# A change to a kernel

A Trainium2 kernel in Tile. Each change is traced through the code before it is run; then its result is given, and at the end why.

## The inputs

From the reference program:

~~~python
kernel_name = 'mk_hybrid_d1_jaxref_r8_485be2'
~~~

The reference program's inputs, by name, type and shape:

~~~text
L0_attn_a_x: float32 [16, 256, 128]
L0_attn_a_w_qkv: float32 [128, 384]
L0_attn_a_w_out: float32 [128, 128]
L0_attn_a_head_scales: float32 [8]
L0_attn_b_Wq: float32 [128, 128]
L0_attn_b_Wk: float32 [128, 128]
L0_attn_b_Wv: float32 [128, 128]
L0_ffn_Wr: float32 [8, 128]
L0_ffn_br: float32 [8]
L0_ffn_W1: float32 [8, 512, 128]
L0_ffn_b1: float32 [8, 512]
L0_ffn_W2: float32 [8, 128, 512]
L0_ffn_b2: float32 [8, 128]
L0_ffn_gamma: float32 [128]
L0_ffn_beta: float32 [128]
~~~

## The kernel

This version passes the check below. Parts that the changes do not touch are left out, as marked.

~~~python
import math
from contextlib import ExitStack
import concourse.bass as bass
import concourse.tile as tile
from concourse import mybir
from concourse.masks import make_causal_mask, make_identity
from concourse._compat import with_exitstack
F32 = mybir.dt.float32
I32 = mybir.dt.int32
AF = mybir.ActivationFunctionType
ALU = mybir.AluOpType
AX = mybir.AxisListType
ENG = mybir.EngineType
PSUM = bass.MemoryType.PSUM
DRAM = bass.MemoryType.DRAM
P = 128
T = 256
NT = T // P
C = 128
HA, DA = 8, 16
# ... lines 21 to 27 stand in the diff
EPS = 1e-5
NEG = -1e30
LAG = {"a": 7, "b": 11}
def tiles_of(ct):
    return 2 * ct + E - 1
# ... lines 33 to 36 left out
C_LT = C_G + E
C_I = C_LT + E * E
C_N = C_I + NEM
@with_exitstack
def block_kernel(
    ctx: ExitStack,
    tc: tile.TileContext,
    x: bass.AP,
    wqT_a: bass.AP,
    wk_a: bass.AP,
    wv_a: bass.AP,
    wo_a: bass.AP,
    hs: bass.AP,
    wq_b: bass.AP,
    wk_b: bass.AP,
    wv_b: bass.AP,
    wr: bass.AP,
    br: bass.AP,
    we: bass.AP,
    gamma: bass.AP,
    beta: bass.AP,
    cst: bass.AP,
    out: bass.AP,
):
    nc = tc.nc
    NBE = x.shape[0] // T
    assert sum(CHUNKS) == NBE
    const = ctx.enter_context(tc.tile_pool(name="const", bufs=1))
    work = ctx.enter_context(tc.tile_pool(name="work", bufs=2))
# ... lines 66 to 73 stand in the diff
        before, open_ = pool_last
        if group is None or (open_ and open_[0][1] != group):
            before = [j for j, _ in open_] or before
            open_ = []
        for j in before:
            tc.add_manual_dep(i.ins, j.name, NOSYNC, reason="order of the source")
        if group is None:
            pool_last[:] = [[i.ins], []]
        else:
            pool_last[:] = [before, open_ + [(i.ins, group)]]
        return i
    xb = [const.tile([P, NT, C], F32, name=f"x{b}") for b in range(NBE)]
    def load_x(b):
        nc.sync.dma_start(
            out=xb[b], in_=x[b * T:(b + 1) * T, :].rearrange("(t p) c -> p t c", p=P)
        )
    def loaded(name, ap, eng=nc.sync):
        t = const.tile(list(ap.shape), F32, name=name)
# ... lines 92 to 97 left out
    wqk_a = const.tile([P, 2, C], F32, name="wqk_a")
# ... lines 99 to 105 left out
    br_sb = const.tile([P, E], F32, name="br_sb")
# ... lines 107 to 109 left out
    xs = [dpool.tile([tiles_of(NT * n) * P, C], F32, name=f"xs{i}") for i, n in enumerate(CHUNKS)]
    os = [dpool.tile([tiles_of(NT * n) * P, C], F32, name=f"os{i}") for i, n in enumerate(CHUNKS)]
    zero = const.tile([P, C], F32, name="zero")
    nc.vector.memset(zero, 0.0)
    for r in xs:
        nc.sync.dma_start(
            out=r.rearrange("(p j) c -> p j c", p=P),
            in_=zero.unsqueeze(1).to_broadcast([P, r.shape[0] // P, C]),
        )
    for b in range(8, NBE):
        load_x(b)
    gamma_sb = const.tile([P, C], F32, name="gamma_sb")
    nc.sync.dma_start(out=gamma_sb, in_=gamma.partition_broadcast(P))
    beta_sb = const.tile([P, C], F32, name="beta_sb")
    nc.sync.dma_start(out=beta_sb, in_=beta.partition_broadcast(P))
    wq_b_sb = loaded("wq_b_sb", wq_b)
    wqk_b = const.tile([P, 2, C], F32, name="wqk_b")
    nc.sync.dma_start(out=wqk_b[:, 1, :], in_=wk_b)
    wv_b_sb = loaded("wv_b_sb", wv_b)
    ident = const.tile([P, P], F32, name="ident")
    make_identity(nc, ident)
    cmask = const.tile([P, P], F32, name="cmask")
    make_causal_mask(nc, cmask, NEG)
    ones = const.tile([P, P], F32, name="ones")
    nc.gpsimd.memset(ones, 1.0)
    mhalf = const.tile([P, NT], F32, name="mhalf")
    nc.gpsimd.memset(mhalf, -0.5)
    mfold = const.tile([P, C], F32, name="mfold")
    nc.vector.scalar_tensor_tensor(
        out=mfold, in0=cst_sb[:, C_DD:C_DD + C], scalar=hs_sb[:, 0:1],
        in1=cst_sb[:, C_ID:C_ID + C], op0=ALU.mult, op1=ALU.add,
    )
    wq_ps = ps_mm.tile([P, C], F32, tag="mm", name="wq_ps")
    nc.tensor.matmul(wq_ps, lhsT=wqT_a_sb, rhs=mfold, start=True, stop=True)
# ... lines 144 to 169 stand in the diff
                ALU.subtract, ALU.mult,
            )
    def transposed(src, n):
        ps = ps_mm.tile([P, T], F32, tag="mm", name=f"tp_{n}")
        for t in range(NT):
            nc.tensor.transpose(ps[:, t * P:(t + 1) * P], src[:, t, :], ident)
        dst = work.tile([P, T], F32, tag="xT2", name=f"xT2_{n}", bufs=3)
        nc.scalar.copy(dst, ps)
        return dst
    class Unit:
        def __init__(self, kind, b):
            self.kind, self.b, self.n = kind, b, f"{kind}{b}"
            self.causal = kind == "a"
            self.nh, self.d = (HA, DA) if self.causal else (HB, DB)
            self.nq = self.nh // 4
# ... lines 185 to 204 stand in the diff
            wqk = wqk_a if self.causal else wqk_b
            ps = ps_mm.tile([P, 2, T], F32, tag="mm", name=f"pj_{self.n}")
            for w in range(2):
                nc.tensor.matmul(
                    ps[:, w, :], lhsT=wqk[:, w, :], rhs=self.xnT, start=True, stop=True
# ... lines 210 to 221 stand in the diff
            wv = wv_a_sb if self.causal else wv_b_sb
            for t in range(NT):
                nc.tensor.matmul(
                    ps[:, t, :], lhsT=self.xnT[:, t * P:(t + 1) * P], rhs=wv,
                    start=True, stop=True,
                )
            nc.scalar.copy(
                self.va[:, :, :, 0:self.d],
                ps.rearrange("p t (h d) -> p t h d", d=self.d),
            )
        def scores(self, k):
            quad, pair = divmod(k, 2)
            if k == 0:
# ... lines 235 to 241 stand in the diff
            for t, col, nk in blocks:
                def part(t=t, col=col, nk=nk):
                    for j in range(2):
                        r = 32 * (2 * pair + j)
                        nc.tensor.matmul(
                            ps[:, j, col:col + nk],
                            lhsT=qT[r:r + self.d, t * P:(t + 1) * P],
                            rhs=kT[r:r + self.d, 0:nk],
                            start=True, stop=True,
                        )
                parts.append(part)
            def after():
                heads = slice(2 * k, 2 * k + 2)
                if self.causal:
                    dg = ps.rearrange("p j (a k) -> p j a k", k=P)[:, :, 0:3:2, :]
                    nc.vector.tensor_tensor(
                        dg, dg,
                        cmask.unsqueeze(1).unsqueeze(1).to_broadcast([P, 2, 2, P]), ALU.add,
                    )
                    for t, col, nk in blocks:
                        nc.vector.tensor_reduce(
                            self.m[:, t, heads], ps[:, :, col:col + nk],
                            axis=AX.X, op=ALU.max, negate=True,
                        )
                else:
                    nc.vector.tensor_reduce(
                        self.m[:, :, heads].rearrange("p t j -> p j t"),
                        ps.rearrange("p j (t k) -> p j t k", k=T),
                        axis=AX.X, op=ALU.max, negate=True,
                    )
            return parts, after
        def shift(self):
            ps = ps_mm.tile([self.nh, T], F32, tag="mm", name=f"mt_{self.n}")
            for t in range(NT):
# ... lines 276 to 289 stand in the diff
            parts = []
            for t, col, q0 in blocks:
                def part(t=t, col=col, q0=q0):
                    for j in range(2):
                        r = 32 * (2 * pair + j)
                        nc.tensor.matmul(
                            ps[:, j, col:col + T - q0],
                            lhsT=kT[r:r + d1, t * P:(t + 1) * P],
                            rhs=qT[r:r + d1, q0:T],
                            start=True, stop=True,
                        )
                parts.append(part)
            def after():
                w = 2 * T - P if self.causal else 2 * T
                pT = work.tile([P, 2, 512], F32, tag="pT", name=f"pT_{self.n}_{k}", bufs=6)
                nc.scalar.activation(pT[:, :, 0:w], ps[:, :, 0:w], AF.Exp)
                if self.causal:
                    dg = pT.rearrange("p j (a k) -> p j a k", k=P)[:, :, 0:3:2, :]
                    pooled(nc.gpsimd.affine_select(
# ... lines 309 to 313 left out
        def weighted(self, qp):
            ps = ps_mm.tile([P, 2, T], F32, tag="mm", name=f"av_{self.n}_{qp}")
            for i in range(2):
                quad = 2 * qp + i
                for t in range(NT):
                    q0 = P if self.causal and t == 1 else 0
                    for j in range(4):
                        nc.tensor.matmul(
                            ps[32 * j:32 * j + 32, i, q0:T],
                            lhsT=self.va[:, t, quad * 4 + j, :],
                            rhs=self.pT[2 * quad + j // 2]
                            [:, j % 2, t * T:t * T + T - q0],
                            start=(t == 0), stop=(t == 1),
                        )
            av = work.tile([P, 2, T], F32, tag="avs", name=f"avs_{self.n}_{qp}", bufs=4)
            nc.scalar.copy(av, ps)
            self.avs[qp] = av
        def end_a(self):
            d = DA
            ps = ps_mm.tile([P, 2, 2, P], F32, tag="mm", name=f"ot_{self.n}")
# ... lines 334 to 348 left out
            pt = ps_mm.tile([P, T], F32, tag="mm", name=f"onp_{self.n}")
# ... lines 350 to 354 left out
        def end_a3(self):
            py = ps_mm.tile([P, 2, C], F32, tag="mm", name=f"y_{self.n}")
# ... lines 357 to 361 left out
            nc.vector.tensor_tensor(xb[self.b], py, xb[self.b], ALU.add)
        def end_b(self, t):
            d = DB
            if t == 0:
                self.on = work.tile([P, 2, C], F32, tag="on", name=f"on_{self.n}")
            ps = ps_mm.tile([P, 4, P], F32, tag="mm", name=f"ot_{self.n}_{t}")
            for quad in range(4):
                nc.tensor.transpose(
                    ps[:, quad, :], self.avs[quad // 2][:, quad % 2, t * P:(t + 1) * P], ident
                )
            pv = ps.rearrange("p q (j s) -> p (q j) s", s=32)
            rec = small.tile([P, HB], F32, tag="rec", name=f"rec_{self.n}_{t}")
            nc.vector.reciprocal(rec, pv[:, :, d])
            nc.vector.tensor_tensor(
                self.on[:, t, :].rearrange("p (h d) -> p h d", d=d), pv[:, :, 0:d],
                rec.unsqueeze(2).to_broadcast([P, HB, d]), ALU.mult,
            )
            if t == 1:
                pooled(nc.gpsimd.tensor_tensor(xb[self.b], self.on, xb[self.b], ALU.add))
    class Chunk:
        def __init__(self, layer, c):
            self.layer, self.c, self.n = layer, c, f"{layer}{c}"
            self.b0 = sum(CHUNKS[:c])
            self.nb = CHUNKS[c]
            self.ct = NT * self.nb
            self.ne = tiles_of(self.ct)
            self.nbt = (self.ne + TB - 1) // TB
            self.xs, self.os = xs[c], os[c]
            self.tgt, self.tgtT = {}, {}
# ... lines 391 to 399 stand in the diff
            if self.lg is None:
                self.lg = small.tile(
                    [P, self.ct, E], F32, tag="rl", name=f"rl_{self.n}", bufs=2
                )
            tT = self.tgtT.pop(b)
            ps = ps_mm.tile([P, NT, E], F32, tag="mm", name=f"lg_{self.n}_{b}")
            for t in range(NT):
                nc.tensor.matmul(
                    ps[:, t, :], lhsT=tT[:, t * P:(t + 1) * P], rhs=wr_sb,
                    start=True, stop=True,
                )
            t0 = (b - self.b0) * NT
            nc.vector.tensor_tensor(
# ... lines 413 to 419 stand in the diff
            def best(lg, i):
                m = small.tile([P, CT], F32, tag=f"rm{i}", name=f"rm{i}_{self.n}", bufs=1)
                nc.vector.tensor_reduce(m, lg, axis=AX.X, op=ALU.max)
                eq = small.tile(shape, F32, tag="req", name=f"req{i}_{self.n}", bufs=2)
                nc.vector.tensor_tensor(
                    eq, lg, m.unsqueeze(2).to_broadcast(shape), ALU.is_equal
                )
                nc.vector.tensor_tensor(eq, eq, desc, ALU.mult)
                k = small.tile([P, CT], F32, tag="rk", name=f"rk{i}_{self.n}", bufs=2)
                nc.vector.tensor_reduce(k, eq, axis=AX.X, op=ALU.max)
                one = small.tile(shape, F32, tag=f"one{i}", name=f"one{i}_{self.n}", bufs=2)
                nc.vector.tensor_tensor(
# ... lines 432 to 449 stand in the diff
            nc.vector.tensor_scalar(wa, ex, 1.0, None, ALU.add)
            nc.vector.reciprocal(wa, wa)
            nc.vector.tensor_tensor(self.w[:, 1, :], ex, wa, ALU.mult)
        def count(self):
            n = self.ct * E
            ps = ps_mm.tile([n, P], F32, tag="mm", name=f"dt_{self.n}")
# ... lines 456 to 458 left out
            tot = small.tile([n, P], F32, tag="dtot", name=f"dtot_{self.n}", bufs=1)
            nc.vector.tensor_copy(tot, ps)
            self.tot = tot
        def ranks(self):
            n, tot = self.ct * E, self.tot
            ps = ps_mm.tile([P, n + E], F32, tag="mm", name=f"dr_{self.n}")
# ... lines 465 to 471 left out
            nc.tensor.matmul(
                ps[:, n:n + E], lhsT=tot, rhs=cst_sb[0:n, C_G:C_G + E], start=True, stop=True
            )
            rk = small.tile([P, n + E], F32, tag="drk", name=f"drk_{self.n}", bufs=1)
            nc.vector.tensor_copy(rk, ps)
# ... lines 477 to 483 stand in the diff
            nc.vector.tensor_tensor(
                cmp, rk[:, k8:k8 + E].unsqueeze(2).to_broadcast(shape),
                cst_sb[:, C_I:C_I + CT].unsqueeze(1).to_broadcast(shape), ALU.is_gt,
            )
            nt = small.tile([P, E], F32, tag="dn", name=f"dn_{n}", bufs=1)
            nc.vector.tensor_reduce(nt, cmp, axis=AX.X, op=ALU.add)
            shape = [P, E, E]
            lt = small.tile(shape, F32, tag="dl", name=f"dl_{n}", bufs=1)
            nc.vector.tensor_tensor(
                lt, nt.unsqueeze(1).to_broadcast(shape),
                cst_sb[:, C_LT:C_LT + E * E].rearrange("p (a b) -> p a b", b=E), ALU.mult,
            )
            off = small.tile([P, E], F32, tag="do", name=f"do_{n}", bufs=1)
            nc.vector.tensor_reduce(off, lt, axis=AX.X, op=ALU.add)
            shape = [P, CT, E]
            at = small.tile(shape, F32, tag="dA", name=f"dA_{n}", bufs=1)
            nc.vector.tensor_tensor(
# ... lines 501 to 514 stand in the diff
            )
            shape = [P, ne, E]
            cmp = small.tile(shape, F32, tag="dp", name=f"dp_{n}", bufs=1)
            nc.vector.tensor_tensor(
                cmp, cst_sb[:, C_I:C_I + ne].unsqueeze(2).to_broadcast(shape),
                end.unsqueeze(1).to_broadcast(shape), ALU.is_ge,
            )
            te = small.tile([P, ne], F32, tag="dq", name=f"dq_{n}", bufs=1)
            nc.vector.tensor_reduce(te, cmp, axis=AX.X, op=ALU.add)
            ti = small.tile([P, ne], I32, tag="dti", name=f"dti_{n}", bufs=2)
            nc.vector.tensor_scalar(ti, te, float(E - 1), None, ALU.min)
            self.ti = ti
        def scatter(self, t, k):
            i = nc.gpsimd.indirect_dma_start(
                out=self.xs, out_offset=bass.IndirectOffsetOnAxis(
                    ap=self.idx[:, k, t:t + 1], axis=0),
                in_=self.tgt[t // NT][:, t % NT, :], in_offset=None,
                bounds_check=self.ne * P - 1, oob_is_err=False,
            )
            g = f"sc_{self.n}"
# ... lines 535 to 554 stand in the diff
                in_=self.xs[b * TB * P:(b * TB + k) * P, :].rearrange("(j p) c -> p j c", p=P),
            )
            self.s[f"x{b}"] = x4
        def turn_rows(self, b):
            k = min(TB, self.ne - b * TB)
            x4 = self.s.pop(f"x{b}")
            ps = ps_mm.tile([P, TB * P], F32, tag="mm", name=f"xt_{self.n}_{b}")
            for j in range(k):
                nc.tensor.transpose(ps[:, j * P:(j + 1) * P], x4[:, j, :], ident)
            xT = work.tile([P, TB * P], F32, tag="xT", name=f"xT_{self.n}_{b}")
            nc.vector.tensor_copy(xT[:, 0:k * P], ps[:, 0:k * P])
            self.s[f"xT{b}"] = xT
# ... lines 567 to 573 stand in the diff
                    ps[:, f, :], lhsT=w[:, f * P:(f + 1) * P],
                    rhs=self.s[f"xT{b}"][:, j * P:(j + 1) * P], start=True, stop=True,
                )
            for f in range(NF):
                bias = w[:, W_B1 + f:W_B1 + f + 1]
                if f == NF - 1:
                    nc.vector.tensor_scalar(hT[:, f, :], ps[:, f, :], bias, 0.0, ALU.add, ALU.max)
# ... lines 581 to 583 left out
        def down(self, i):
            b, j = divmod(i, TB)
            w, hT = self.s.pop(f"w{i}"), self.s.pop(f"h{i}")
            ps = ps_mm.tile([P, C], F32, tag="mm", name=f"o_{self.n}_{i}")
            for f in range(NF):
                nc.tensor.matmul(
                    ps, lhsT=hT[:, f, :], rhs=w[:, W_2 + f * C:W_2 + (f + 1) * C],
                    start=(f == 0), stop=(f == NF - 1),
                )
# ... lines 593 to 611 stand in the diff
                b, j = divmod(i, TB)
# ... lines 613 to 717 stand in the diff
        for k in range(u.pairs):
            s_at[slot + k] = (u, k)
# ... lines 720 to 774 stand in the diff
                if ps:
                    ps[t]()
                if pt:
                    pt[t]()
            if fs:
# ... lines 780 to 797 stand in the diff
        dtype=np.float32,
    ) / np.sqrt(3.0, dtype=np.float32)
    c = np.zeros((P, C_N), np.float32)
    for h in range(HA):
# ... lines 802 to 805 left out
    c[:, C_DESC:C_DESC + E] = np.arange(E, 0, -1, dtype=np.float32)
    i = np.arange(P)
    c[:, C_U:C_U + P] = i[:, None] < i
    same = i[:, None] % E == i % E
    c[:, C_L:C_L + P] = same & (i[:, None] // E < i // E)
    c[:, C_G:C_G + E] = i[:, None] % E == i[:E]
    c[:, C_LT:C_LT + E * E] = (P * (i[:E, None] > i[:E])).reshape(-1)
    c[:, C_I:C_I + NEM] = P * np.arange(NEM)
    return c
def kernel(**inputs):
# ... lines 816 to 821 left out
    arrays = {
        "x": x.reshape(-1, C),
        "wqT_a": w_qkv[:, 0:C].T,
        "wk_a": w_qkv[:, C:2 * C],
        "wv_a": w_qkv[:, 2 * C:3 * C],
        "wo_a": a["L0_attn_a_w_out"],
        "hs": np.repeat(a["L0_attn_a_head_scales"], DA).reshape(C, 1),
        "wq_b": a["L0_attn_b_Wq"].T,
        "wk_b": a["L0_attn_b_Wk"].T,
# ... lines 831 to 838 left out
        ], axis=2),
# ... lines 840 to 845 left out
    args = [
        nc.dram_tensor(k, v.shape, mybir.dt.from_np(v.dtype), kind="ExternalInput").ap()
        for k, v in arrays.items()
    ]
    args.append(nc.dram_tensor("out_dram", (x.size // C, C), F32, kind="ExternalOutput").ap())
# ... lines 851 to 854 left out
~~~

## The check

Each version is built for the chip and then run in the instruction-level simulator with its race detector on. The run must end, and the outputs must be finite and agree with the reference within bounds. A version can fail by a data race, a semaphore race, a deadlock, NaN or inf, wrong values, a read of memory that it has not written, or a refusal by the build. The simulator fills memory that was never written with NaN and refuses most reads of bytes that still belong to an earlier tile. Tile gives a tile its slot at its first write; tiles of one tag take their slots in the order in which the code first writes them, while other ready work may be reordered; a deadlock over slots is found when the kernel is built.

## Change 1, to the kernel above

~~~diff
--- before.py
+++ after.py
@@ -21,7 +21,7 @@
 HB, DB = 16, 8
 E, F = 8, 512
 NF = F // P
-CHUNKS = (3, 5, 5, 3)
+CHUNKS = (3, 4, 6, 3)
 CTM = NT * max(CHUNKS)
 TB = 4
 W_2, W_B2, W_B1, W_N = F, 2 * F, 2 * F + C, 2 * F + C + NF
@@ -66,8 +66,8 @@
     small = ctx.enter_context(tc.tile_pool(name="small", bufs=4))
     dpool = ctx.enter_context(tc.tile_pool(name="dram", bufs=1, space=DRAM))
     ps_att = ctx.enter_context(tc.tile_pool(name="ps_att", bufs=2, space=PSUM))
-    ps_h = ctx.enter_context(tc.tile_pool(name="ps_h", bufs=2, space=PSUM))
-    ps_mm = ctx.enter_context(tc.tile_pool(name="ps_mm", bufs=2, space=PSUM))
+    ps_mm = ctx.enter_context(tc.tile_pool(name="ps_mm", bufs=4, space=PSUM))
+    ctx.enter_context(tc.manual_schedule(engines={ENG.PE, ENG.DVE, ENG.Activation, ENG.SP}))
     NOSYNC = mybir.DependencyInfo(mybir.DependencyClass.NoSync, mybir.DependencyReason.DATA)
     pool_last = [[], []]
     def pooled(i, group=None):
@@ -144,26 +144,30 @@
     nc.vector.tensor_copy(wqk_a[:, 0, :], wq_ps)
     nc.vector.tensor_scalar(wqk_b[:, 0, :], wq_b_sb, 1.0 / math.sqrt(DB), None, ALU.mult)
     NQK = 3
-    qk_big = [const.tile([P, 2, HB // 4, T], F32, name=f"qk{i}") for i in range(NQK)]
+    qk_big = [const.tile([P, HB // 4, 2, T], F32, name=f"qk{i}") for i in range(NQK)]
     v_big = [const.tile([P, NT, HB, 32], F32, name=f"v{i}") for i in range(NQK)]
     def cleared(kind, i):
         d = DA if kind == "a" else DB
-        nc.vector.memset(qk_big[i][:, 1, :, :], 1.0)
+        nc.vector.memset(qk_big[i][:, :, 1, :], 1.0)
         pooled(nc.gpsimd.memset(v_big[i], 0.0))
         pooled(nc.gpsimd.memset(v_big[i][:, :, :, d:d + 1], 1.0))
     for i in range(NQK):
         cleared("a", i)
+    qk_mem = [dpool.tile([P, 2 * T], F32, name=f"qkm{i}") for i in range(3)]
     order_b = [(NQK - 1 + b) % NQK for b in range(NBE)]
-    def layernorm(src, dst, n):
-        st = small.tile([P, NT, 6], F32, tag="st", name=f"st_{n}")
-        mv = small.tile([P, NT, 2], F32, tag="mv", name=f"mv_{n}")
+    def statistics(src, n):
+        st = small.tile([P, NT, 6], F32, tag="st", name=f"st_{n}", bufs=6)
+        mv = small.tile([P, NT, 2], F32, tag="mv", name=f"mv_{n}", bufs=6)
         for t in range(NT):
             nc.vector.bn_stats(st[:, t, :], src[:, t, :])
         for t in range(NT):
             nc.vector.bn_aggr(mv[:, t, :], st[:, t, :])
-        r = small.tile([P, NT], F32, tag="lnr", name=f"lnr_{n}")
+        r = small.tile([P, NT], F32, tag="lnr", name=f"lnr_{n}", bufs=6)
         pooled(nc.gpsimd.tensor_scalar(r, mv[:, :, 1], EPS, None, ALU.add))
         pooled(nc.gpsimd.tensor_tensor(r, r, mhalf, ALU.pow))
+        return mv, r
+    def normed(src, dst, stats):
+        mv, r = stats
         for t in range(NT):
             nc.vector.tensor_scalar(
                 dst[:, t, :], src[:, t, :], mv[:, t, 0:1], r[:, t:t + 1],
@@ -185,20 +189,23 @@
             self.pairs = self.nh // 2
             if self.causal:
                 i, half = divmod(b % (2 * NQK), 2)
-                self.qk = qk_big[i][:, :, 2 * half:2 * half + 2, :]
+                self.qk = qk_big[i][:, 2 * half:2 * half + 2, :, :]
                 self.va = v_big[i][:, :, HA * half:HA * half + HA, :]
             else:
                 i = order_b[b]
                 self.qk, self.va = qk_big[i], v_big[i]
                 if b < NQK:
                     self.clear = i
+            self.mem = b % len(qk_mem)
             self.pT = {}
             self.avs = {}
         def norm(self):
             if not self.causal and self.b < NQK:
                 cleared("b", self.clear)
+            self.st = statistics(xb[self.b], self.n)
+        def norm2(self):
             self.xn = work.tile([P, NT, C], F32, tag="xn", name=f"xn_{self.n}")
-            layernorm(xb[self.b], self.xn, self.n)
+            normed(xb[self.b], self.xn, self.st)
         def turn(self):
             self.xnT = transposed(self.xn, self.n)
         def project(self):
@@ -210,12 +217,20 @@
                 )
             sg = work.tile([P, 2, T], F32, tag="qks", name=f"qks_{self.n}")
             nc.scalar.copy(sg, ps)
-            d = self.d
-            for h in range(self.nh):
-                quad, j = divmod(h, 4)
-                nc.scalar.dma_start(
-                    out=self.qk[32 * j:32 * j + d, :, quad, :],
-                    in_=sg[h * d:(h + 1) * d, :, :],
+            self.sg = sg
+        def spread(self):
+            nc.sync.dma_start(
+                out=qk_mem[self.mem].rearrange("p (w t) -> p w t", w=2), in_=self.sg
+            )
+        def spread2(self):
+            d, nq = self.d, self.nq
+            src = qk_mem[self.mem].rearrange(
+                "(q j i) w -> j i q w", q=nq, j=4
+            )
+            for j in range(4):
+                nc.sync.dma_start(
+                    out=self.qk[32 * j:32 * j + d].rearrange("i q w t -> i q (w t)"),
+                    in_=src[j],
                 )
         def values(self):
             ps = ps_mm.tile([P, NT, C], F32, tag="mm", name=f"v_{self.n}")
@@ -235,7 +250,7 @@
                 self.m = small.tile(
                     [P, NT, self.nh], F32, tag="m", name=f"m_{self.n}", bufs=3
                 )
-            qT, kT = self.qk[:, 0, quad, :], self.qk[:, 1, quad, :]
+            qT, kT = self.qk[:, quad, 0, :], self.qk[:, quad, 1, :]
             ps = ps_att.tile([P, 2, 512], F32, tag="att", name=f"s_{self.n}_{k}")
             blocks = ((0, 0, P), (1, P, T)) if self.causal else ((0, 0, T), (1, T, T))
             parts = []
@@ -276,14 +291,16 @@
                 nc.tensor.transpose(ps[:, t * P:(t + 1) * P], self.m[:, t, :], ident)
             ms = work.tile([self.nh, T], F32, tag="ms", name=f"ms_{self.n}")
             nc.scalar.copy(ms, ps)
+            self.ms = ms
+        def shift2(self):
             for quad in range(self.nq):
-                nc.scalar.dma_start(
-                    out=self.qk[self.d::32, 0, quad, :],
-                    in_=ms[4 * quad:4 * quad + 4, :],
+                nc.sync.dma_start(
+                    out=self.qk[self.d::32, quad, 0, :],
+                    in_=self.ms[4 * quad:4 * quad + 4, :],
                 )
         def weights(self, k):
             quad, pair = divmod(k, 2)
-            qT, kT = self.qk[:, 0, quad, :], self.qk[:, 1, quad, :]
+            qT, kT = self.qk[:, quad, 0, :], self.qk[:, quad, 1, :]
             d1 = self.d + 1
             ps = ps_att.tile([P, 2, 512], F32, tag="att", name=f"st_{self.n}_{k}")
             blocks = ((0, 0, 0), (1, T, P)) if self.causal else ((0, 0, 0), (1, T, 0))
@@ -391,9 +408,14 @@
             self.s = {}
             self.lg = None
         def norm(self, b):
+            self.s[f"st{b}"] = statistics(xb[b], f"{self.n}_{b}")
+        def norm2(self, b):
             t = work.tile([P, NT, C], F32, tag="tgt", name=f"tgt_{self.n}_{b}", bufs=12)
-            layernorm(xb[b], t, f"{self.n}_{b}")
+            normed(xb[b], t, self.s.pop(f"st{b}"))
             self.tgt[b - self.b0] = t
+            pooled(nc.gpsimd.tensor_tensor(
+                xb[b], xb[b], beta_sb.unsqueeze(1).to_broadcast([P, NT, C]), ALU.add
+            ))
         def turn(self, b):
             self.tgtT[b] = transposed(self.tgt[b - self.b0], f"{self.n}_{b}")
         def logits(self, b):
@@ -413,7 +435,7 @@
                 self.lg[:, t0:t0 + NT, :], ps,
                 br_sb.unsqueeze(1).to_broadcast([P, NT, E]), ALU.add,
             )
-        def route(self):
+        def route(self, which):
             CT = self.ct
             shape = [P, CT, E]
             desc = cst_sb[:, C_DESC:C_DESC + E].unsqueeze(1).to_broadcast(shape)
@@ -432,18 +454,23 @@
                     one, eq, k.unsqueeze(2).to_broadcast(shape), ALU.is_equal
                 )
                 return m, one
-            m1, one1 = best(self.lg, 0)
-            lg2 = small.tile(shape, F32, tag="rl2", name=f"rl2_{self.n}", bufs=1)
-            nc.vector.scalar_tensor_tensor(
-                out=lg2, in0=one1, scalar=NEG, in1=self.lg, op0=ALU.mult, op1=ALU.add
-            )
-            m2, one2 = best(lg2, 1)
-            self.one = (one1, one2)
+            if which == 0:
+                self.m1, self.one1 = best(self.lg, 0)
+                self.lg2 = small.tile(shape, F32, tag="rl2", name=f"rl2_{self.n}", bufs=1)
+                nc.vector.scalar_tensor_tensor(
+                    out=self.lg2, in0=self.one1, scalar=NEG, in1=self.lg,
+                    op0=ALU.mult, op1=ALU.add,
+                )
+                return
+            self.m2, self.one2 = best(self.lg2, 1)
+            self.one = (self.one1, self.one2)
             m = small.tile(shape, F32, tag="dm", name=f"dm_{self.n}", bufs=1)
-            nc.vector.tensor_tensor(m, one1, one2, ALU.add)
+            nc.vector.tensor_tensor(m, self.one1, self.one2, ALU.add)
             self.m = m
+        def gates(self):
+            CT = self.ct
             ex = small.tile([P, CT], F32, tag="rex", name=f"rex_{self.n}", bufs=1)
-            nc.vector.tensor_tensor(ex, m2, m1, ALU.subtract)
+            nc.vector.tensor_tensor(ex, self.m2, self.m1, ALU.subtract)
             nc.scalar.activation(ex, ex, AF.Exp)
             self.w = small.tile([P, 2, CT], F32, tag="rw", name=f"rw_{self.n}", bufs=3)
             wa = self.w[:, 0, :]
@@ -477,7 +504,6 @@
             self.rk = rk
         def slots(self):
             CT, n, rk = self.ct, self.n, self.rk
-            ne = self.ne
             k8 = CT * E
             shape = [P, E, CT]
             cmp = small.tile(shape, F32, tag="dc", name=f"dc_{n}", bufs=1)
@@ -501,14 +527,18 @@
                 at, rk[:, 0:k8].rearrange("p (t e) -> p t e", e=E),
                 off.unsqueeze(1).to_broadcast(shape), ALU.add,
             )
-            idx = small.tile([P, 2, CT], I32, tag="didx", name=f"didx_{n}", bufs=3)
-            for k in range(2):
-                sl = small.tile(shape, F32, tag="dsl", name=f"dsl_{n}{k}", bufs=2)
-                nc.vector.tensor_tensor(sl, at, self.one[k], ALU.mult)
-                sf = small.tile([P, CT], F32, tag="dsf", name=f"dsf_{n}{k}", bufs=2)
-                nc.vector.tensor_reduce(sf, sl, axis=AX.X, op=ALU.add)
-                nc.vector.tensor_copy(idx[:, k, :], sf)
-            self.idx = idx
+            self.idx = small.tile([P, 2, CT], I32, tag="didx", name=f"didx_{n}", bufs=3)
+            self.at, self.nt, self.off = at, nt, off
+            self.places(0)
+        def places(self, k):
+            CT, n = self.ct, self.n
+            sl = small.tile([P, CT, E], F32, tag="dsl", name=f"dsl_{n}{k}", bufs=2)
+            nc.vector.tensor_tensor(sl, self.at, self.one[k], ALU.mult)
+            sf = small.tile([P, CT], F32, tag="dsf", name=f"dsf_{n}{k}", bufs=2)
+            nc.vector.tensor_reduce(sf, sl, axis=AX.X, op=ALU.add)
+            nc.vector.tensor_copy(self.idx[:, k, :], sf)
+        def owners(self):
+            n, ne, nt, off = self.n, self.ne, self.nt, self.off
             end = small.tile([P, E], F32, tag="de", name=f"de_{n}", bufs=1)
             nc.vector.scalar_tensor_tensor(
                 out=end, in0=nt, scalar=float(P), in1=off, op0=ALU.mult, op1=ALU.add
@@ -535,20 +565,28 @@
             tc.declare_no_dep(i.ins, group=g, reason="each row is written once")
             tc.add_to_no_dep_group(g, i.ins)
             pooled(i, g)
-        def load(self, b):
+        def registers(self, b):
             k = min(TB, self.ne - b * TB)
-            regs = nc.values_load_multi_w_load_instructions(
+            self.regs = nc.values_load_multi_w_load_instructions(
                 self.ti[0:1, b * TB:b * TB + k], engines=[ENG.SP],
                 min_val=0, max_val=E - 1,
                 skip_runtime_bounds_check_because="a minimum with E - 1 of a count",
             )[1]
-            for j in range(k):
-                w = work.tile([P, W_N], F32, tag="we", name=f"we_{self.n}_{b * TB + j}", bufs=6)
-                nc.sync.dma_start(
-                    out=w,
-                    in_=we[bass.ds(regs[j], 1), :, :].rearrange("a p w -> (a p) w"),
-                )
-                self.s[f"w{b * TB + j}"] = w
+        def load(self, i):
+            if i >= self.ne:
+                return
+            b, j = divmod(i, TB)
+            if j == 0:
+                self.registers(b)
+            w = work.tile([P, W_N], F32, tag="we", name=f"we_{self.n}_{i}", bufs=6)
+            nc.sync.dma_start(
+                out=w, in_=we[bass.ds(self.regs[j], 1), :, :].rearrange("a p w -> (a p) w")
+            )
+            self.s[f"w{i}"] = w
+        def rows(self, b):
+            if b >= self.nbt:
+                return
+            k = min(TB, self.ne - b * TB)
             x4 = work.tile([P, TB, C], F32, tag="x4", name=f"x4_{self.n}_{b}", bufs=2)
             nc.sync.dma_start(
                 out=x4[:, 0:k, :],
@@ -567,7 +605,7 @@
         def up(self, i):
             b, j = divmod(i, TB)
             w = self.s[f"w{i}"]
-            ps = ps_h.tile([P, NF, P], F32, tag="h", name=f"h_{self.n}_{i}")
+            ps = ps_mm.tile([P, NF, P], F32, tag="mm", name=f"h_{self.n}_{i}")
             hT = work.tile([P, NF, P], F32, tag="hT", name=f"hT_{self.n}_{i}", bufs=3)
             for f in range(NF):
                 nc.tensor.matmul(
@@ -593,19 +631,23 @@
             if j == 0:
                 self.s["o4"] = work.tile([P, TB, C], F32, tag="o4", name=f"o4_{self.n}_{b}")
             nc.vector.tensor_tensor(self.s["o4"][:, j, :], ps, w[:, W_B2:W_B2 + C], ALU.add)
+            self.s[f"o{b}"] = self.s["o4"]
+        def store(self, b):
             k = min(TB, self.ne - b * TB)
-            if j == k - 1:
-                nc.sync.dma_start(
-                    out=self.os[b * TB * P:(b * TB + k) * P, :]
-                    .rearrange("(j p) c -> p j c", p=P),
-                    in_=self.s["o4"][:, 0:k, :],
-                )
+            nc.sync.dma_start(
+                out=self.os[b * TB * P:(b * TB + k) * P, :].rearrange("(j p) c -> p j c", p=P),
+                in_=self.s.pop(f"o{b}")[:, 0:k, :],
+            )
+        AHEAD = 4
+        def begin(self):
+            for i in range(self.AHEAD):
+                self.load(i)
+                if i == 0:
+                    self.rows(0)
+            self.rows(1)
         def steps(self):
             def first():
-                self.load(0)
                 self.turn_rows(0)
-                if self.nbt > 1:
-                    self.load(1)
                 self.up(0)
             yield first
             for i in range(1, self.ne + 1):
@@ -613,105 +655,131 @@
                 def one(i=i, b=b, j=j):
                     if i < self.ne:
                         self.up(i)
-                    if j == 0 and b + 1 < self.nbt and b > 0:
-                        self.load(b + 1)
+                    if j == 1 and b > 0:
+                        self.store(b - 1)
                 def two(i=i, b=b, j=j):
                     self.down(i - 1)
+                    self.load(i + self.AHEAD - 1)
                     if j == 2 and b + 1 < self.nbt:
                         self.turn_rows(b + 1)
+                        self.rows(b + 2)
+                    if i == self.ne:
+                        for q in range(self.nbt):
+                            if f"o{q}" in self.s:
+                                self.store(q)
                 yield one
                 yield two
-        def gather(self, b, k):
+        def gather(self, b, k, t):
             q = b - self.b0
-            r = work.tile([P, NT, C], F32, tag=f"r{k}", name=f"r{k}_{self.n}_{b}")
-            for t in range(NT):
-                pooled(nc.gpsimd.indirect_dma_start(
-                    out=r[:, t, :], out_offset=None, in_=self.os,
-                    in_offset=bass.IndirectOffsetOnAxis(
-                        ap=self.idx[:, k, q * NT + t:q * NT + t + 1], axis=0),
-                    bounds_check=self.ne * P - 1, oob_is_err=False,
-                ))
-            self.s[f"r{k}_{b}"] = r
+            if t == 0:
+                self.s[f"r{k}_{b}"] = work.tile(
+                    [P, NT, C], F32, tag=f"r{k}", name=f"r{k}_{self.n}_{b}"
+                )
+            pooled(nc.gpsimd.indirect_dma_start(
+                out=self.s[f"r{k}_{b}"][:, t, :], out_offset=None, in_=self.os,
+                in_offset=bass.IndirectOffsetOnAxis(
+                    ap=self.idx[:, k, q * NT + t:q * NT + t + 1], axis=0),
+                bounds_check=self.ne * P - 1, oob_is_err=False,
+            ))
         def combine(self, b):
             q = b - self.b0
-            y = work.tile([P, NT, C], F32, tag="y", name=f"y_{self.n}_{b}")
-            for t in range(NT):
-                for k in range(2):
+            y = work.tile([P, NT, C], F32, tag="y", name=f"y_{self.n}_{b}", bufs=3)
+            for k in range(2):
+                for t in range(NT):
                     nc.vector.scalar_tensor_tensor(
                         out=y[:, t, :], in0=self.s[f"r{k}_{b}"][:, t, :],
                         scalar=self.w[:, k, q * NT + t:q * NT + t + 1],
                         in1=(y if k else self.tgt[q])[:, t, :], op0=ALU.mult, op1=ALU.add,
                     )
-            layernorm(y, y, f"{self.n}_{b}y")
-            shape = [P, NT, C]
-            pooled(nc.gpsimd.tensor_tensor(
-                y, y, gamma_sb.unsqueeze(1).to_broadcast(shape), ALU.mult
-            ))
-            pooled(nc.gpsimd.tensor_tensor(
-                y, y, beta_sb.unsqueeze(1).to_broadcast(shape), ALU.add
-            ))
-            pooled(nc.gpsimd.tensor_tensor(xb[b], xb[b], y, ALU.add))
-            if self.layer == "D":
-                nc.sync.dma_start(
-                    out=out[b * T:(b + 1) * T, :].rearrange("(t p) c -> p t c", p=P),
-                    in_=xb[b],
-                )
+            self.s[f"y{b}"] = y, statistics(y, f"{self.n}_{b}y")
+        def combine2(self, b):
+            y, (mv, r) = self.s.pop(f"y{b}")
+            for t in range(NT):
+                nc.vector.scalar_tensor_tensor(
+                    out=y[:, t, :], in0=y[:, t, :], scalar=mv[:, t, 0:1], in1=gamma_sb,
+                    op0=ALU.subtract, op1=ALU.mult,
+                )
+            for t in range(NT):
+                nc.vector.scalar_tensor_tensor(
+                    out=xb[b][:, t, :], in0=y[:, t, :], scalar=r[:, t:t + 1],
+                    in1=xb[b][:, t, :], op0=ALU.mult, op1=ALU.add,
+                )
+        def write(self, b):
+            nc.sync.dma_start(
+                out=out[b * T:(b + 1) * T, :].rearrange("(t p) c -> p t c", p=P), in_=xb[b]
+            )
     due = {}
+    now = [0]
     combined = set()
-    ready = []
-    active = {"steps": None, "chunk": None}
-    now = [0]
-    def at(slot, fn):
-        due.setdefault(max(slot, now[0] + 1), []).append(fn)
+    moves = []
+    queue = []
+    active = [None]
+    def moves_in(t):
+        return 2 if t % 2 and t < 2 * start_of["b", CHUNKS[0]] else 1
+    def at(half, fn):
+        due.setdefault(max(half, now[0] + 1), []).append(fn)
+    class Work:
+        def __init__(self, ch, by):
+            self.ch, self.by, self.ready, self.begun = ch, by, None, None
+            self.steps, self.left = ch.steps(), 2 * ch.ne + 1
+    def gathered(ch):
+        later, moves[:] = moves[:], []
+        for b in range(ch.b0, ch.b0 + ch.nb):
+            for k in range(2):
+                for t in range(NT):
+                    moves.append(lambda b=b, k=k, t=t: ch.gather(b, k, t))
+            def then(b=b):
+                at(now[0] + 4, lambda: ch.combine(b))
+                def last():
+                    ch.combine2(b)
+                    combined.add((ch.layer, b))
+                at(now[0] + 7, last)
+                if ch.layer == "D":
+                    at(now[0] + 9, lambda: ch.write(b))
+            moves.append(("then", then))
+        moves.extend(later)
     def expert_step():
-        if active["steps"] is None:
-            if not ready or ready[0][0] > now[0]:
-                return False
-            active["chunk"] = ready.pop(0)[1]
-            active["steps"] = active["chunk"].steps()
-            active["left"] = 2 * active["chunk"].ne + 1
-        fn = next(active["steps"], None)
-        if fn is None:
-            ch = active["chunk"]
-            active["steps"] = None
-            slot = now[0] + 1
-            for b in range(ch.b0, ch.b0 + ch.nb):
+        if active[0] is None:
+            if not queue or queue[0].begun is None or now[0] < queue[0].begun + 3:
+                return
+            active[0] = queue.pop(0)
+        w = active[0]
+        next(w.steps)()
+        w.left -= 1
+        if w.left == 0:
+            active[0] = None
+            gathered(w.ch)
+    def expert_loads():
+        if queue and queue[0].begun is None and queue[0].ready is not None:
+            if now[0] >= queue[0].ready and (active[0] is None or active[0].left <= 4):
+                queue[0].ch.begin()
+                queue[0].begun = now[0]
+    def finished(b, chunk, work_):
+        s = now[0]
+        at(s + 1, lambda: chunk.norm(b))
+        at(s + 4, lambda: chunk.norm2(b))
+        at(s + 5, lambda: chunk.turn(b))
+        at(s + 7, lambda: chunk.logits(b))
+        if b == chunk.b0 + chunk.nb - 1:
+            at(s + 8, lambda: chunk.route(0))
+            at(s + 9, lambda: chunk.route(1))
+            at(s + 11, chunk.count)
+            at(s + 12, chunk.ranks)
+            at(s + 13, chunk.slots)
+            def scatters():
                 for k in range(2):
-                    at(slot, lambda b=b, k=k: ch.gather(b, k))
-                    slot += 1
-                def last(b=b):
-                    ch.combine(b)
-                    combined.add((ch.layer, b))
-                at(slot + 1, last)
-            return expert_step()
-        fn()
-        active["left"] -= 1
-        return True
-    def finished(kind, b, chunk):
-        s = now[0] + 1
-        at(s, lambda: chunk.norm(b))
-        at(s + 1, lambda: chunk.turn(b))
-        at(s + 2, lambda: chunk.logits(b))
-        if b == chunk.b0 + chunk.nb - 1:
-            at(s + 3, chunk.route)
-            at(s + 4, chunk.count)
-            at(s + 5, chunk.ranks)
-            at(s + 6, chunk.slots)
-            n = 0
-            for t in range(chunk.ct):
-                for k in range(2):
-                    at(s + 7 + n // 2, lambda t=t, k=k: chunk.scatter(t, k))
-                    n += 1
-            at(s + 7 + (n + 1) // 2, lambda: ready.append((now[0] + 1, chunk)))
-    chunk_of = {}
-    for layer in "BD":
-        for c in range(len(CHUNKS)):
-            ch = Chunk(layer, c)
-            for b in range(ch.b0, ch.b0 + ch.nb):
-                chunk_of[layer, b] = ch
-    seq = []
-    slot = 6
-    units = [Unit(k, b) for k in "ab" for b in range(NBE)]
+                    for t in range(chunk.ct):
+                        moves.append(lambda t=t, k=k: chunk.scatter(t, k))
+                def then():
+                    work_.ready = now[0] + 2
+                moves.append(("then", then))
+            at(s + 13, scatters)
+            at(s + 14, lambda: chunk.places(1))
+            at(s + 15, chunk.owners)
+            at(s + 16, chunk.gates)
+    seq = [("a", b) for b in range(NBE)] + [("b", b) for b in range(NBE)]
+    units = [Unit(*u) for u in seq]
+    slot = 10
     s_at, st_at = {}, {}
     for u in units:
         u.start = slot
@@ -720,55 +788,63 @@
             st_at[slot + k + LAG[u.kind]] = (u, k)
         slot += u.pairs
     last_slot = slot + LAG["b"]
+    start_of = {(u.kind, u.b): u.start for u in units}
+    chunk_of = {}
+    for layer in "BD":
+        for c in range(len(CHUNKS)):
+            ch = Chunk(layer, c)
+            by = 2 * (start_of["b", ch.b0] - 16) if layer == "B" else 2 * last_slot
+            w = Work(ch, by)
+            queue.append(w)
+            for b in range(ch.b0, ch.b0 + ch.nb):
+                chunk_of[layer, b] = ch, w
+    spare = [w for w in queue if w.ch.layer == "D" and w.ch.c >= len(CHUNKS) - 2]
     for u in units:
-        S = u.start
-        if u.kind == "b":
-            def norm(u=u):
-                while ("B", u.b) not in combined:
-                    wait_for(u)
-                u.norm()
-        else:
-            norm = u.norm
-        at(S - 5, norm)
-        at(S - 4, u.turn)
-        at(S - 3, u.project)
-        at(S - 2, u.values)
-        at(S + u.pairs, u.shift)
+        S, lag = 2 * u.start, 2 * LAG[u.kind]
+        def norm(u=u):
+            assert u.kind == "a" or ("B", u.b) in combined, (u.n, now[0] // 2)
+            u.norm()
+        at(S - 18, norm)
+        at(S - 15, u.norm2)
+        at(S - 14, u.turn)
+        at(S - 12, u.project)
+        at(S - 10, u.spread)
+        at(S - 9, u.values)
+        at(S - 8, u.spread2)
+        at(S + 2 * u.pairs, u.shift)
+        at(S + 2 * u.pairs + 2, u.shift2)
         for qp in range(u.nq // 2):
-            at(S + LAG[u.kind] + 4 * qp + 5, lambda u=u, qp=qp: u.weighted(qp))
-        e = S + LAG[u.kind] + u.pairs + 2
-        ch = chunk_of["B" if u.kind == "a" else "D", u.b]
+            at(S + lag + 8 * qp + 9, lambda u=u, qp=qp: u.weighted(qp))
+        e = S + lag + 2 * u.pairs + 3
         if u.kind == "a":
             at(e, u.end_a)
             at(e + 1, u.end_a2)
-            def end(u=u, ch=ch):
+            def end(u=u):
                 u.end_a3()
-                finished(u.kind, u.b, ch)
-            at(e + 2, end)
+                finished(u.b, *chunk_of["B", u.b])
+            at(e + 3, end)
         else:
             at(e, lambda u=u: u.end_b(0))
-            def end(u=u, ch=ch):
+            def end(u=u):
                 u.end_b(1)
-                finished(u.kind, u.b, ch)
+                finished(u.b, *chunk_of["D", u.b])
             at(e + 1, end)
-    def wait_for(u):
-        raise RuntimeError(f"{u.n} in slot {now[0]} waits for the experts")
-    PACE, TAIL = 2.25, 4.0
-    start_of = {(u.kind, u.b): u.start for u in units}
     def pace():
-        if now[0] >= last_slot:
-            return TAIL
-        ch = active["chunk"]
-        if active["steps"] is None or ch.layer == "D":
-            return PACE
-        left = start_of["b", ch.b0] - 10 - now[0]
-        return max(PACE, active["left"] / max(left, 1))
-    credit = [0.0]
-    def run():
-        while now[0] < last_slot or due or ready or active["steps"] is not None:
-            i = now[0]
-            s = s_at.get(i)
-            st = st_at.get(i)
+        t = now[0]
+        if t >= 2 * last_slot:
+            return 2.0
+        rate, total = 0.0, 0
+        for w in ([active[0]] if active[0] else []) + queue:
+            if w in spare:
+                continue
+            total += w.left
+            rate = max(rate, total / max(w.by - t, 1))
+        return rate
+    credit = 0.0
+    while now[0] < 2 * last_slot or due or moves or queue or active[0]:
+        i, half = divmod(now[0], 2)
+        if half == 0:
+            s, st = s_at.get(i), st_at.get(i)
             ps, fs = s[0].scores(s[1]) if s else ([], None)
             pt, ft = st[0].weights(st[1]) if st else ([], None)
             for t in range(2):
@@ -780,18 +856,22 @@
                 fs()
             if ft:
                 ft()
-            fns = due.pop(i, [])
-            credit[0] += pace()
-            n = int(credit[0])
-            credit[0] -= n
-            for k in range(max(n, len(fns))):
-                if k < len(fns):
-                    fns[k]()
-                if k < n:
-                    expert_step()
-            now[0] += 1
-    with tc.manual_schedule(engines={ENG.PE}):
-        run()
+        n = moves_in(now[0])
+        while moves and (n > 0 or isinstance(moves[0], tuple)):
+            m = moves.pop(0)
+            if isinstance(m, tuple):
+                m[1]()
+            else:
+                m()
+                n -= 1
+        expert_loads()
+        credit = min(credit + pace(), 3.0)
+        while credit >= 1.0:
+            expert_step()
+            credit -= 1.0
+        for fn in due.pop(now[0], []):
+            fn()
+        now[0] += 1
 def _constants(np):
     dirs = np.array(
         [[(i >> 2 & 1) * 2 - 1, (i >> 1 & 1) * 2 - 1, (i & 1) * 2 - 1] for i in range(HA)],
~~~

### Trace

1. The diff, in order.
   - `CHUNKS` becomes (3,4,6,3), which changes the shapes of `xs`/`os` and the chunk tables.
   - `ps_h` is gone and tag "mm" has 4 slots. DVE, Activation and SP join PE in the manual schedule.
   - `qk_big` becomes [P, quad, 2, T], and `qk_mem` (3 DRAM tiles) is new.
   - `layernorm` splits into `statistics` (st/mv/lnr, 6 slots) and `normed`.
   - `Unit` gains `norm2`, `spread`, `spread2` and `shift2`.
   - `Chunk` splits `route`, `gates`, `places`, `owners`, `load`, `rows`, `store` and `gather`. Beta moves into `norm2`, and `combine2` and `write` appear.
   - The driver now counts half slots, with a `moves` list and a new `pace`.

2. PSUM. "att" is [P,2,512] F32, 4 KiB or 2 banks, times 2 slots: 4 banks. The largest "mm" tile, `h` [P,4,128], is 2 KiB, one bank, times 4 slots: 4 banks. That totals 8, the number of banks per partition the Trainium skill states for PSUM.

3. Chunk shapes. The sum is 16. `max(CHUNKS)`=6 gives ct=12, ne=2*12+7=31, and count rows 12*8=96 ≤ 128. These fit.

4. qk layout. `"(q j i) w -> j i q w"` takes row h*d+i to quad q, place j. `out` is [d, nq, (w t)], with w and t adjacent in the new layout. `scores` reads `self.qk[:, quad, 0, :]`, the same place. The memset `[:, :, 1, :]` still covers all of K, including row d. `shift2` writes q row d at S+2*pairs+2 (a: S+10), before `weights` at S+14. The path agrees.

5. Beta. `norm2` adds beta to `xb[b]` after `normed` has read it. `combine2` forms ((y-mean)*gamma)*r + xb. The sum is the old one.

6. Start times. a units: start = 10+4b slots (4 pairs each). b units: 74+8b. So b0 has S=148 halves, and `last_slot` is 202+11=213, half 426.

7. Does the assert in `norm` fire? Chunk B0: a2 ends at half 64, `slots` at 77, 12 scatters at 1.5 per half, ready about 87, first step 90. `by`=2*(74-16)=116, 39 steps, rate 39/26=1.5, finished by 115. Four gathers end at 118, `combine` at 122, `combine2` at 125. b0's `norm` is at 130. For B1 (`by` 164), b3 has `combine2` near 173 against 178. For B2 (`by` 228), b7 has about 238 against 242. The assert is met.

8. tgt has 12 slots, and DVE runs in code order. `norm2` of layer B is at 52+8b: b15 at 172, when b3 to b14 are live. Combine of b3 is at about 170, in front of it. In layer D, b15's `norm2` is at 434. D1 is paced to be done by 425, so its first combine is about 433. Tight, but ordered the right way.

9. r0/r1 have 2 slots. At 1.5 moves per half the third block's first gather (121) precedes combine of the first (122). A cycle needs a later Pool operation that DVE waits for, directly or through another engine, before that combine. `statistics` is consumed three halves later, so likely none stands in that one-half window.

10. "we" has 6 slots: `begin` runs at `left <= 4`, with at most 2 weights live, plus `AHEAD`=4. x4: both old tiles are turned by then (ne=19: last at i=14). o4: `store(b - 1)` in `one` at j=1 precedes the new tile's first write in `two`. Last stores for ne=19, 23 and 31 come through the `i == self.ne` loop.

11. scatter order. k=0 moves start at s+14. k=1 moves come after at least 6 k=0 moves, so after `places(1)` at s+14.

12. v_big is shared between a and b units, and `norm` was moved earlier relative to S. `at(S - 18, norm)` runs `cleared("b", self.clear)` for b<3. b0: half 148-18=130, buffer `order_b[0]`=(3-1+0)%3=2. Which a unit last uses buffer 2? `divmod(11 % 6, 2)`=(2,1), so a11, whose `self.va` is the second half of `v_big[2]`. a11 has start 54, S=108, lag 14. Its last `weights` are at slot 54+3+7=64, half 128. Its `weighted` is at `S + lag + 8 * qp + 9` = 131.

   So the code writes `memset(v_big[i], 0.0)` in half 130 and reads `lhsT=self.va[:, t, quad * 4 + j, :]` for a11 in half 131. Does any line refill it between? a11's `values` ran at S-9=99 and no other writer of a11's values follows. Does `at` shift either one? `max(half, now[0] + 1)` leaves both, as both were registered before the loop. In the old code b0 started at 70, `norm` at 65, and a11's `weighted` at 50+7+5=62, so the clear came after.

13. The same arithmetic for the others. b1: `norm` at 146, buffer 0, last used by a13 (start 62), `weighted` at 124+23=147. b2: `norm` at 162, buffer 1, a15 (start 70), `weighted` at 163. a10, a12 and a14 are weighted 8 halves earlier and escape. K is unharmed: a11's `weights` ended at 128.

14. Is this a race? No. Tile derives dependences from the traced order, so the memset waits for the copy into `va`, and a11's matmul waits for the memset. The read is ordered, of initialized but wrong bytes.

15. What do those bytes give? `cleared("b", i)` sets all to 0 and column d=DB=8 to 1. For an a head, d=DA=16, the denominator column is 16, set by `cleared("a", i)` as `[:, :, :, d:d + 1]`. It is now 0. So `weighted` yields 0 in column 16 and in every value column except 8. `end_a`'s division lines are left out; `end_b` prints the form, `reciprocal(rec, pv[:, :, d])` then multiply. With the column of ones serving as denominator, 1/0 is inf and 0*inf is NaN, which `end_a3` adds into `xb[11]`.

16. Other reuse: b3 takes buffer 2 with `values` at 196-9=187, and b0's second `weighted` is also at 187. b0's was registered first in `due`, so it runs first. That one holds.

17. Weighing. Slots, banks and the assert hold, so the build should go through. The clearing of `v_big` one half ahead of the last reads by a11, a13 and a15 is certain on every schedule, since the traced order fixes it. Zero denominators make inf and NaN the forecast. Finite wrong values would follow only if the unprinted lines of `end_a` guard the division.

Verdict before the run: it produces NaN or inf (chance of passing: 6 in 100).

### Result

The version produced NaN or inf.

~~~text
NonfiniteError: rec_a11_3119 has 32768 nonfinite elements, 100%
~~~

## Trying a fix

Steps 12 to 15 found this fault. The message's `rec_a11_3119`, likely a11's reciprocal tile in the unprinted lines, is 100% nonfinite: all 32768 elements. The clearing, for b0 to b2 alike, must follow its a unit's `weighted` yet precede `values`; `norm2` lies between.

~~~diff
--- before.py
+++ after.py
@@ -201,8 +201,8 @@
             self.avs = {}
         def norm(self):
+            self.st = statistics(xb[self.b], self.n)
+        def norm2(self):
             if not self.causal and self.b < NQK:
                 cleared("b", self.clear)
-            self.st = statistics(xb[self.b], self.n)
-        def norm2(self):
             self.xn = work.tile([P, NT, C], F32, tag="xn", name=f"xn_{self.n}")
             normed(xb[self.b], self.xn, self.st)
~~~

The clears move to halves 133, 149 and 165, after the `weighted` calls of a11, a13 and a15 at 131, 147 and 163. They still precede `values` at 139, 155 and 171 and `spread2` one half later. No tile is added. The memsets change place in the Pool and DVE orders, but they wait only on earlier work. A second fault in layer D, hidden by the NaN, is the remaining risk. Chance of passing: 88 in 100.

The patched version read memory that it had not written, or went out of bounds.

~~~text
RuntimeError: Attempt to read data for sbuf tensor o4_B1_5_4157 (id: 603) accessed memory that's potentially conflicting with
  - o4_B1_3_3730 (line 632, id: 537)
~~~

### A second try, on top of the first

The NaN of a11 no longer shows; another fault that it hid does. The message refuses a read of `o4_B1_5` on bytes that still belong to `o4_B1_3`. In `down`, key `"o4"` names the running tile, and `self.s[f"o{b}"]` makes that same key for b=4. `store(4)` pops it at i=21, but `down(20)` sets it again for batch 5. At i=23, `f"o{q}" in self.s` holds for q=4, so `store(4)` runs on tile 5 with k=4. Part j=3 was never written, since ne=23 leaves batch 5 three tiles, and batch 4's rows are overwritten. Chunks with ne=31 slip likewise; ne=19 ends at batch 4 and escapes. The added `self.s[f"o{b}"] = self.s["o4"]` set it off. A repair can give each batch one key of its own, which `down` can do directly.

~~~diff
--- before.py
+++ after.py
@@ -630,7 +630,6 @@
                 )
             if j == 0:
-                self.s["o4"] = work.tile([P, TB, C], F32, tag="o4", name=f"o4_{self.n}_{b}")
-            nc.vector.tensor_tensor(self.s["o4"][:, j, :], ps, w[:, W_B2:W_B2 + C], ALU.add)
-            self.s[f"o{b}"] = self.s["o4"]
+                self.s[f"o{b}"] = work.tile([P, TB, C], F32, tag="o4", name=f"o4_{self.n}_{b}")
+            nc.vector.tensor_tensor(self.s[f"o{b}"][:, j, :], ps, w[:, W_B2:W_B2 + C], ALU.add)
         def store(self, b):
             k = min(TB, self.ne - b * TB)
~~~

Each batch now has one key, set at j=0 and popped by its only store, so the closing loop finds the last batch alone and reads only the three parts that `down` wrote. The tag keeps two slots, and a new tile's first write still follows the store of the tile two batches earlier. The patch removes stray stores and adds no wait. What remains is a fault in layer D that neither run reached. Chance of passing: 88 in 100.

The patched version passed the check.

The passing run confirms both hunks together; the patched version was not run on a chip. The first try's run no longer reports a11's NaN, while the key hunk ran only on top of that one. Both faults are cured: the clear stands three halves later, and no part of the change is given up. The first try's "likely" for `rec` rests on left-out lines. Its forecast looked to "layer D", but the hidden fault showed in layer B. The fault in layer D that the second try names as remaining did not show in the passing run.

## Why change 1 failed

Tile orders accesses by the order in which instructions are traced, so a clear traced ahead of a read is waited for: the read is no race, but it sees the cleared bytes. A chip would also use the cleared values and give wrong results (not run). Before the change, b0's `norm` stood in slot 65, after a11's `weighted` in slot 62.

The second rule is that of a Python dictionary: a fixed key equal to a formatted one names the same entry. The old `down` stored the running tile itself at `if j == k - 1:`, and no `f"o{b}"` key existed to meet `"o4"`. The simulator refused the stray store because the part j=3 of `o4_B1_5` that it read had never been written, so its bytes still belonged to `o4_B1_3`.

The trace in hindsight. Steps 12 to 15 decided the first fault, and their cause is the right one.

Step 10 wrongly passes the stores of `o4` at "Last stores for ne=19, 23 and 31 come through the `i == self.ne` loop": for ne=23 and 31 (nbt 6 and 8) that loop also stores the last batch's tile over batch 4. Only ne=19 is sound. The NaN hid this second fault; the first try's run showed it, and the patched version has one key per batch.

That the build finished settles the assert and slot doubts of steps 7 to 9. Step 15 rested on left-out division lines, which the message bears out.

To carry over. When a schedule is re-timed, recompute for each shared buffer where in the traced order it is cleared or refilled and where its earlier owner last reads it. When tiles are kept in a dictionary under formatted keys, check that no fixed key equals a formatted one.
